# Reworking the tile loop so that each trip covers one whole batch group, with the sync engine's loads, stores and some scalar-engine waits rearranged to match

A Trainium2 kernel in raw Bass, reviewed for correctness before it was run.

## The reference

~~~python
import numpy as np
import jax
import jax.numpy as jnp
def _softmax(x, axis=-1):
    return jax.nn.softmax(x, axis=axis)
def _gelu(x):
    return jax.nn.gelu(x, approximate=True)
def _silu(x):
    return jax.nn.silu(x)
def _sigmoid(x):
    return jax.nn.sigmoid(x)
def _layernorm(x, axis=-1, eps=1e-05):
    m = jnp.mean(x, axis=axis, keepdims=True)
    v = jnp.var(x, axis=axis, keepdims=True)
    return (x - m) / jnp.sqrt(v + eps)
def _scatter_add(tgt, idx, src, axis=0):
    return tgt.at[idx].add(src)
def _segment_sum(src, seg, n):
    return jax.ops.segment_sum(src, seg, n)
kernel_name = 'mk_dlrm_tower_d1_rec_r8_e531a7'
def setup_inputs(seed: int=0):
    np.random.seed(seed)
    _w = jnp.asarray
    def _rec_inputs():
        import jax
        import jax.numpy as jnp
        _tk = jax.random.key(seed)
        dense_ctx = jax.random.normal(jax.random.fold_in(_tk, 190), (512, 16), jnp.float32)
        ids = jnp.stack([jax.random.randint(jax.random.fold_in(_tk, 200 + f), (512,), 0, v, jnp.int32) for f, v in enumerate([1250, 12500, 1250, 1000, 125000, 1000, 12500, 12500, 1000, 1250, 12500, 1250, 1000, 1250, 1000, 1000, 12500, 1250, 12500, 1250, 125000, 1000, 1000, 12500, 1000, 1250, 1250, 1250, 12500, 12500, 12500, 125000, 12500, 12500, 12500, 125000, 1000, 125000, 12500])], axis=1)
        tbl_0 = 0.05 * jax.random.normal(jax.random.fold_in(_tk, 500 + 0), (1250, 16), jnp.float32)
        tbl_1 = 0.05 * jax.random.normal(jax.random.fold_in(_tk, 500 + 1), (12500, 16), jnp.float32)
        tbl_2 = 0.05 * jax.random.normal(jax.random.fold_in(_tk, 500 + 2), (1250, 16), jnp.float32)
        tbl_3 = 0.05 * jax.random.normal(jax.random.fold_in(_tk, 500 + 3), (1000, 16), jnp.float32)
        tbl_4 = 0.05 * jax.random.normal(jax.random.fold_in(_tk, 500 + 4), (125000, 16), jnp.float32)
        tbl_5 = 0.05 * jax.random.normal(jax.random.fold_in(_tk, 500 + 5), (1000, 16), jnp.float32)
        tbl_6 = 0.05 * jax.random.normal(jax.random.fold_in(_tk, 500 + 6), (12500, 16), jnp.float32)
        tbl_7 = 0.05 * jax.random.normal(jax.random.fold_in(_tk, 500 + 7), (12500, 16), jnp.float32)
        tbl_8 = 0.05 * jax.random.normal(jax.random.fold_in(_tk, 500 + 8), (1000, 16), jnp.float32)
        tbl_9 = 0.05 * jax.random.normal(jax.random.fold_in(_tk, 500 + 9), (1250, 16), jnp.float32)
        tbl_10 = 0.05 * jax.random.normal(jax.random.fold_in(_tk, 500 + 10), (12500, 16), jnp.float32)
        tbl_11 = 0.05 * jax.random.normal(jax.random.fold_in(_tk, 500 + 11), (1250, 16), jnp.float32)
        tbl_12 = 0.05 * jax.random.normal(jax.random.fold_in(_tk, 500 + 12), (1000, 16), jnp.float32)
        tbl_13 = 0.05 * jax.random.normal(jax.random.fold_in(_tk, 500 + 13), (1250, 16), jnp.float32)
        tbl_14 = 0.05 * jax.random.normal(jax.random.fold_in(_tk, 500 + 14), (1000, 16), jnp.float32)
        tbl_15 = 0.05 * jax.random.normal(jax.random.fold_in(_tk, 500 + 15), (1000, 16), jnp.float32)
        tbl_16 = 0.05 * jax.random.normal(jax.random.fold_in(_tk, 500 + 16), (12500, 16), jnp.float32)
        tbl_17 = 0.05 * jax.random.normal(jax.random.fold_in(_tk, 500 + 17), (1250, 16), jnp.float32)
        tbl_18 = 0.05 * jax.random.normal(jax.random.fold_in(_tk, 500 + 18), (12500, 16), jnp.float32)
        tbl_19 = 0.05 * jax.random.normal(jax.random.fold_in(_tk, 500 + 19), (1250, 16), jnp.float32)
        tbl_20 = 0.05 * jax.random.normal(jax.random.fold_in(_tk, 500 + 20), (125000, 16), jnp.float32)
        tbl_21 = 0.05 * jax.random.normal(jax.random.fold_in(_tk, 500 + 21), (1000, 16), jnp.float32)
        tbl_22 = 0.05 * jax.random.normal(jax.random.fold_in(_tk, 500 + 22), (1000, 16), jnp.float32)
        tbl_23 = 0.05 * jax.random.normal(jax.random.fold_in(_tk, 500 + 23), (12500, 16), jnp.float32)
        tbl_24 = 0.05 * jax.random.normal(jax.random.fold_in(_tk, 500 + 24), (1000, 16), jnp.float32)
        tbl_25 = 0.05 * jax.random.normal(jax.random.fold_in(_tk, 500 + 25), (1250, 16), jnp.float32)
        tbl_26 = 0.05 * jax.random.normal(jax.random.fold_in(_tk, 500 + 26), (1250, 16), jnp.float32)
        tbl_27 = 0.05 * jax.random.normal(jax.random.fold_in(_tk, 500 + 27), (1250, 16), jnp.float32)
        tbl_28 = 0.05 * jax.random.normal(jax.random.fold_in(_tk, 500 + 28), (12500, 16), jnp.float32)
        tbl_29 = 0.05 * jax.random.normal(jax.random.fold_in(_tk, 500 + 29), (12500, 16), jnp.float32)
        tbl_30 = 0.05 * jax.random.normal(jax.random.fold_in(_tk, 500 + 30), (12500, 16), jnp.float32)
        tbl_31 = 0.05 * jax.random.normal(jax.random.fold_in(_tk, 500 + 31), (125000, 16), jnp.float32)
        tbl_32 = 0.05 * jax.random.normal(jax.random.fold_in(_tk, 500 + 32), (12500, 16), jnp.float32)
        tbl_33 = 0.05 * jax.random.normal(jax.random.fold_in(_tk, 500 + 33), (12500, 16), jnp.float32)
        tbl_34 = 0.05 * jax.random.normal(jax.random.fold_in(_tk, 500 + 34), (12500, 16), jnp.float32)
        tbl_35 = 0.05 * jax.random.normal(jax.random.fold_in(_tk, 500 + 35), (125000, 16), jnp.float32)
        tbl_36 = 0.05 * jax.random.normal(jax.random.fold_in(_tk, 500 + 36), (1000, 16), jnp.float32)
        tbl_37 = 0.05 * jax.random.normal(jax.random.fold_in(_tk, 500 + 37), (125000, 16), jnp.float32)
        tbl_38 = 0.05 * jax.random.normal(jax.random.fold_in(_tk, 500 + 38), (12500, 16), jnp.float32)
        _rk = jax.random.fold_in(_tk, 7)
        W_top1 = 0.05 * jax.random.normal(jax.random.fold_in(_tk, 801), (400, 512), jnp.float32)
        W_top2 = 0.0441942 * jax.random.normal(jax.random.fold_in(_tk, 802), (512, 256), jnp.float32)
        W_top3 = 0.0625 * jax.random.normal(jax.random.fold_in(_tk, 803), (256, 1), jnp.float32)
        b_top1 = jnp.zeros((512,), jnp.float32)
        b_top2 = jnp.zeros((256,), jnp.float32)
        return (dense_ctx, ids, tbl_0, tbl_1, tbl_2, tbl_3, tbl_4, tbl_5, tbl_6, tbl_7, tbl_8, tbl_9, tbl_10, tbl_11, tbl_12, tbl_13, tbl_14, tbl_15, tbl_16, tbl_17, tbl_18, tbl_19, tbl_20, tbl_21, tbl_22, tbl_23, tbl_24, tbl_25, tbl_26, tbl_27, tbl_28, tbl_29, tbl_30, tbl_31, tbl_32, tbl_33, tbl_34, tbl_35, tbl_36, tbl_37, tbl_38, W_top1, b_top1, W_top2, b_top2, W_top3)
    dense_ctx, ids, tbl_0, tbl_1, tbl_2, tbl_3, tbl_4, tbl_5, tbl_6, tbl_7, tbl_8, tbl_9, tbl_10, tbl_11, tbl_12, tbl_13, tbl_14, tbl_15, tbl_16, tbl_17, tbl_18, tbl_19, tbl_20, tbl_21, tbl_22, tbl_23, tbl_24, tbl_25, tbl_26, tbl_27, tbl_28, tbl_29, tbl_30, tbl_31, tbl_32, tbl_33, tbl_34, tbl_35, tbl_36, tbl_37, tbl_38, W_top1, b_top1, W_top2, b_top2, W_top3 = _rec_inputs()
    def _L0_rec_setup():
        import jax, jax.numpy as jnp
        import numpy as np
        B, F0, D = (256, 39, 16)
        CROSS = [128, 128, 128]
        key = jax.random.key(seed)
        k0, k1, k2, k3 = jax.random.split(key, 4)
        inputs = jax.random.normal(k0, (B, F0, D), dtype=jnp.float32)
        f0 = jax.random.normal(k1, (F0 * F0, CROSS[0]), dtype=jnp.float32) * 0.05
        f1 = jax.random.normal(k2, (CROSS[0] * F0, CROSS[1]), dtype=jnp.float32) * 0.05
        f2 = jax.random.normal(k3, (CROSS[1] * F0, CROSS[2]), dtype=jnp.float32) * 0.05
        return {'inputs': inputs, 'f0': f0, 'f1': f1, 'f2': f2}
    _L0_rec_all = _L0_rec_setup()
    _L0_rec_in = {k: v for k, v in _L0_rec_all.items() if k in ('f0', 'f1', 'f2')}
    del _L0_rec_all
    return {'dense_ctx': dense_ctx, 'ids': ids, 'tbl_0': tbl_0, 'tbl_1': tbl_1, 'tbl_2': tbl_2, 'tbl_3': tbl_3, 'tbl_4': tbl_4, 'tbl_5': tbl_5, 'tbl_6': tbl_6, 'tbl_7': tbl_7, 'tbl_8': tbl_8, 'tbl_9': tbl_9, 'tbl_10': tbl_10, 'tbl_11': tbl_11, 'tbl_12': tbl_12, 'tbl_13': tbl_13, 'tbl_14': tbl_14, 'tbl_15': tbl_15, 'tbl_16': tbl_16, 'tbl_17': tbl_17, 'tbl_18': tbl_18, 'tbl_19': tbl_19, 'tbl_20': tbl_20, 'tbl_21': tbl_21, 'tbl_22': tbl_22, 'tbl_23': tbl_23, 'tbl_24': tbl_24, 'tbl_25': tbl_25, 'tbl_26': tbl_26, 'tbl_27': tbl_27, 'tbl_28': tbl_28, 'tbl_29': tbl_29, 'tbl_30': tbl_30, 'tbl_31': tbl_31, 'tbl_32': tbl_32, 'tbl_33': tbl_33, 'tbl_34': tbl_34, 'tbl_35': tbl_35, 'tbl_36': tbl_36, 'tbl_37': tbl_37, 'tbl_38': tbl_38, 'W_top1': W_top1, 'b_top1': b_top1, 'W_top2': W_top2, 'b_top2': b_top2, 'W_top3': W_top3, 'L0_rec_f0': _L0_rec_in['f0'], 'L0_rec_f1': _L0_rec_in['f1'], 'L0_rec_f2': _L0_rec_in['f2']}
def reference(dense_ctx, ids, tbl_0, tbl_1, tbl_2, tbl_3, tbl_4, tbl_5, tbl_6, tbl_7, tbl_8, tbl_9, tbl_10, tbl_11, tbl_12, tbl_13, tbl_14, tbl_15, tbl_16, tbl_17, tbl_18, tbl_19, tbl_20, tbl_21, tbl_22, tbl_23, tbl_24, tbl_25, tbl_26, tbl_27, tbl_28, tbl_29, tbl_30, tbl_31, tbl_32, tbl_33, tbl_34, tbl_35, tbl_36, tbl_37, tbl_38, W_top1, b_top1, W_top2, b_top2, W_top3, L0_rec_f0, L0_rec_f1, L0_rec_f2):
    import jax
    import jax.numpy as jnp
    def _L0_rec_ref(inputs, f0, f1, f2):
        import jax, jax.numpy as jnp
        import numpy as np
        B, F0, D = (256, 39, 16)
        CROSS = [128, 128, 128]
        filters = [f0, f1, f2]
        x0 = inputs
        xk = inputs
        outs = []
        for W in filters:
            b, f, d = x0.shape
            g = xk.shape[1]
            z = jnp.einsum('bfd,bgd->bfgd', x0, xk).reshape(b, f * g, d)
            cur = jnp.einsum('bpd,pm->bmd', z, W)
            outs.append(cur)
            xk = cur
        result = jnp.concatenate(outs, axis=1)
        return jnp.sum(result, axis=-1)
    e = jnp.stack([tbl_0[ids[:, 0]], tbl_1[ids[:, 1]], tbl_2[ids[:, 2]], tbl_3[ids[:, 3]], tbl_4[ids[:, 4]], tbl_5[ids[:, 5]], tbl_6[ids[:, 6]], tbl_7[ids[:, 7]], tbl_8[ids[:, 8]], tbl_9[ids[:, 9]], tbl_10[ids[:, 10]], tbl_11[ids[:, 11]], tbl_12[ids[:, 12]], tbl_13[ids[:, 13]], tbl_14[ids[:, 14]], tbl_15[ids[:, 15]], tbl_16[ids[:, 16]], tbl_17[ids[:, 17]], tbl_18[ids[:, 18]], tbl_19[ids[:, 19]], tbl_20[ids[:, 20]], tbl_21[ids[:, 21]], tbl_22[ids[:, 22]], tbl_23[ids[:, 23]], tbl_24[ids[:, 24]], tbl_25[ids[:, 25]], tbl_26[ids[:, 26]], tbl_27[ids[:, 27]], tbl_28[ids[:, 28]], tbl_29[ids[:, 29]], tbl_30[ids[:, 30]], tbl_31[ids[:, 31]], tbl_32[ids[:, 32]], tbl_33[ids[:, 33]], tbl_34[ids[:, 34]], tbl_35[ids[:, 35]], tbl_36[ids[:, 36]], tbl_37[ids[:, 37]], tbl_38[ids[:, 38]]], axis=1)
    z = _L0_rec_ref(e, L0_rec_f0, L0_rec_f1, L0_rec_f2)
    z = z.reshape(z.shape[0], -1)
    h = jnp.concatenate([z, dense_ctx], axis=1)
    h = jnp.maximum(h @ W_top1 + b_top1, 0.0)
    h = jnp.maximum(h @ W_top2 + b_top2, 0.0)
    y = h @ W_top3
    return y
_drawn_inputs = setup_inputs
def setup_inputs(seed=0):
    import zlib
    import numpy as np
    out = dict(_drawn_inputs(seed))
    spreads = {'b_top1': (0.0, 0.571), 'b_top2': (0.0, 0.1)}
    factors = {'tbl_0': 4.704,
     'tbl_1': 4.91,
     'tbl_2': 4.551,
     'tbl_3': 4.716,
     'tbl_4': 4.879,
     'tbl_5': 4.936,
     'tbl_6': 4.791,
     'tbl_7': 4.743,
     'tbl_8': 4.876,
     'tbl_9': 4.394,
     'tbl_10': 4.827,
     'tbl_11': 4.77,
     'tbl_12': 4.53,
     'tbl_13': 4.608,
     'tbl_14': 4.877,
     'tbl_15': 4.873,
     'tbl_16': 5.605,
     'tbl_17': 4.876,
     'tbl_18': 5.076,
     'tbl_19': 5.292,
     'tbl_20': 4.762,
     'tbl_21': 4.645,
     'tbl_22': 4.565,
     'tbl_23': 4.86,
     'tbl_24': 4.855,
     'tbl_25': 4.538,
     'tbl_26': 4.905,
     'tbl_27': 5.127,
     'tbl_28': 4.712,
     'tbl_29': 5.127,
     'tbl_30': 5.057,
     'tbl_31': 4.163,
     'tbl_32': 4.899,
     'tbl_33': 5.108,
     'tbl_34': 4.672,
     'tbl_35': 4.995,
     'tbl_36': 4.852,
     'tbl_37': 5.084,
     'tbl_38': 5.108,
     'L0_rec_f1': 4.948,
     'L0_rec_f2': 8.0}
    for name, (base, spread) in spreads.items():
        noise = np.random.default_rng([zlib.crc32(name.encode()), seed]).standard_normal(out[name].shape)
        drawn = base * np.exp(spread * noise) if base else spread * noise
        out[name] = jnp.asarray(drawn.astype(out[name].dtype))
    for name, factor in factors.items():
        out[name] = (out[name] * factor).astype(out[name].dtype)
    return out
~~~

## The kernel before

This version passed the check below.

~~~python
from contextlib import ExitStack
import numpy as np
import concourse.bass as bass
from concourse import mybir
F32 = mybir.dt.float32
F32R = mybir.dt.float32r
I32 = mybir.dt.int32
ALU = mybir.AluOpType
ACT = mybir.ActivationFunctionType
AX_X = mybir.AxisListType.X
B = 512
F = 39
D = 16
M = 128
P = 128
FEATURES = 3 * M + 16
H1, H2 = 512, 256
COLS = 512
BLK = 8
GROUPS = B // P
TPG = 4
TILES = GROUPS * TPG
NBLK = COLS // P
LO = 64
KX = LO + F
FG = 10
ROT = 4
C0 = 7
FS = F + 1
SEL_REP = 0
SEL_A = FG
SEL_B = FG + 1
NSEL = FG + 1 + C0
SEL_COLS = NSEL * P + FS
UNITS = 2 * FG + 4
ITEMS = FG + 1 + C0
AHEAD = 4
def items_of(step):
    cross = [("L1", g) for g in range(FG)]
    if step.place == TILES - 1:
        return cross
    if step.place < 0:
        return [None] * FG + [("A", 0)] + [("B", c) for c in range(C0)]
    first = 8 if step.q == TPG - 1 else 4
    return cross[:first] + [("A", 0)] + [("B", c) for c in range(C0)] + cross[first:]
def units_of(item):
    if item is None:
        return [None, None]
    kind, n = item
    if kind == "L1":
        return [("L1", n, 0), ("L1", n, 1)]
    if kind == "B" and (n % 2 == 1 or n == C0 - 1):
        return [("L0", n // 2, 0)]
    return []
def unit_list(step):
    return [u for it in items_of(step) for u in units_of(it)]
def unit_at(step, k):
    return sum(len(units_of(it)) for it in items_of(step)[:k])
def on_pool(unit):
    kind, n, half = unit
    if kind == "L0":
        return n in (0, 2)
    return half == 0
class Step:
    def __init__(self, value, place, group):
        self.value, self.place, self.group = value, place, group
    @property
    def q(self):
        return self.place % TPG
    def back(self, n=1):
        return Step(self.value - n, self.place - n, None)
def units_through(step, u):
    return step.value * UNITS + (4 + u + 1)
def lows_through(step, u):
    while u < 0:
        step, u = step.back(), u + UNITS
    units = unit_list(step)
    pool = on_pool(units[u])
    layer0 = [("L0", n, 0) for n in range(4)]
    first = sum(on_pool(x) == pool for x in layer0)
    every = first + sum(on_pool(("L1", g, h)) == pool for g in range(FG) for h in range(2))
    here = sum(x is not None and on_pool(x) == pool for x in units[:u + 1])
    if step.place < 0:
        return pool, here
    return pool, step.value * every + (first + here)
def reps_through(step, k):
    return step.value * ITEMS + (1 + C0 + k + 1)
def products_through(step, k):
    names = items_of(step)[:k + 1]
    here = sum(it is not None and it[0] != "A" for it in names)
    if step.place < 0:
        return here
    return step.value * (ITEMS - 1) + (C0 + here)
def slot(u):
    return u % 4
def bank(k):
    return (1 + C0 + k) % 3
S_AT = {0: (1, 2, 3, 4, 5), 1: (1, 2, 3, 4, 5), 2: (1, 2, 3, 4, 5), 3: (3, 4, 5, 6, 7)}
L2_AT = (6, 8, 10)
TOP_AT = (12, 14, 16)
PREP_AT = (0, 0, 1, 2)
X0D_AT = (10, 11)
L2_CUT = (0, 13, 26, F)
LAG = 2
GATHERS = F // 3
def cross_network(nc, ids, tables, w0a, w0b, w1, w2, wt1, bt1, wt2, bt2, wt3, dense_t, selectors, identity, mask8, out):
    with ExitStack() as ctx:
        def sb(name, shape, dt=F32):
            return ctx.enter_context(nc.sbuf_tensor(name, shape, dt))
        def ps(name, shape):
            return ctx.enter_context(nc.psum_tensor(name, shape, F32))
        def sem(name):
            return ctx.enter_context(nc.semaphore(name))
        w1_hi = sb("w1_hi", [P, FG * ROT, M], F32R)
        w1_lo = sb("w1_lo", [P, FG * ROT, M], F32R)
        w0_hi = sb("w0_hi", [P, C0, M], F32R)
        w0_lo = sb("w0_lo", [P, C0, M], F32R)
        w2_sb = sb("w2_sb", [P, F, M])
        wt1_sb = sb("wt1_sb", [P, 4, H1])
        wt2_sb = sb("wt2_sb", [P, H1 // P, H2])
        wt3_sb = sb("wt3_sb", [P, H2 // P])
        bt1_sb = sb("bt1_sb", [P, H1 // P])
        bt2_sb = sb("bt2_sb", [P, H2 // P])
        sel = sb("sel", [KX, SEL_COLS], F32R)
        ident = sb("ident", [P, P])
        mask_sb = sb("mask_sb", [P, BLK])
        ids_now = sb("ids_now", [P, F], I32)
        emb = sb("emb", [P, F, D])
        x0_cols = sb("x0_cols", [KX, TPG * COLS], F32R)
        x0_last = sb("x0_last", [KX, COLS], F32R)
        x0_three = sb("x0_three", [P, COLS])
        x0_rows = sb("x0_rows", [P, TPG * NBLK, FS])
        z = sb("z", [P, 4, 2, COLS])
        z_hi = sb("z_hi", [P, 4, 2, COLS], F32R)
        z_lo = sb("z_lo", [P, 4, 2, COLS], F32R)
        x1_rot = sb("x1_rot", [P, 2, ROT, COLS])
        x2_sb = sb("x2_sb", [P, COLS])
        x2_rows = sb("x2_rows", [P, NBLK, P])
        diag = sb("diag", [P, NBLK, BLK, FS])
        s_sb = sb("s_sb", [P, FS, P])
        r0_tile = sb("r0_tile", [P, 2, NBLK * BLK])
        r0_sb = sb("r0_sb", [P, P])
        r2_sb = sb("r2_sb", [P, P])
        dense_sb = sb("dense_sb", [16, P])
        h1_sb = x2_rows
        h2_sb = sb("h2_sb", [P, H2 // P, P])
        y_sb = sb("y_sb", [1, P])
        w1_raw = s_sb
        zf = z[:, :, :, :].rearrange("p a b n -> p (a b n)")
        w0a_raw = x1_rot[:, 0, :, :].rearrange("p a n -> p (a n)")[:, 0:C0 * M].rearrange("p (c m) -> p c m", c=C0)
        w0b_raw = x1_rot[:, 0, :, :].rearrange("p a n -> p (a n)")[:, C0 * M:2 * C0 * M].rearrange("p (c m) -> p c m", c=C0)
        w0_raw = x1_rot[:, 1, :, :].rearrange("p a n -> p (a n)")[:, 0:C0 * M].rearrange("p (c m) -> p c m", c=C0)
        sel_raw = zf[0:KX, 0:SEL_COLS]
        rep = [ps(f"rep{i}", [P, COLS]) for i in range(3)]
        acc0 = ps("acc0", [P, COLS])
        acc1 = [ps(f"acc1_{i}", [P, COLS]) for i in range(2)]
        side = [ps("side_t", [P, COLS]), ps("side_s", [P, COLS])]
        ids_in = sem("ids_in")
        weights_in = sem("weights_in")
        w1_in = sem("w1_in")
        top_in = sem("top_in")
        dense_in = sem("dense_in")
        blank = sem("blank")
        w0_sum = sem("w0_sum")
        w_hi_done = sem("w_hi_done")
        w_lo_done = sem("w_lo_done")
        gathered = sem("gathered")
        prep_t = sem("prep_t")
        cols_hi = sem("cols_hi")
        cols_lo = sem("cols_lo")
        rows_t = sem("rows_t")
        rows_in = sem("rows_in")
        last_in = sem("last_in")
        rep_ready = sem("rep_ready")
        three_in = sem("three_in")
        prod = sem("prod")
        hi_done = sem("hi_done")
        lo_pool = sem("lo_pool")
        lo_dve = sem("lo_dve")
        unit_done = sem("unit_done")
        x1_in = sem("x1_in")
        x1_turned = sem("x1_turned")
        r0_done = sem("r0_done")
        r0_in = sem("r0_in")
        x2_in = sem("x2_in")
        x2_t = sem("x2_t")
        x2_rows_in = sem("x2_rows_in")
        diag_in = sem("diag_in")
        s_ready = sem("s_ready")
        s_in = sem("s_in")
        r2_ready = sem("r2_ready")
        r2_in = sem("r2_in")
        h1_ready = sem("h1_ready")
        h1_in = sem("h1_in")
        h2_ready = sem("h2_ready")
        h2_in = sem("h2_in")
        y_ready = sem("y_ready")
        y_in = sem("y_in")
        y_out = sem("y_out")
        lo_sem = {True: lo_pool, False: lo_dve}
        block = ctx.enter_context(nc.Block())
        def run_steps(eng, step_of):
            step_of(Step(0, 0, 0))
            with eng.Fori(0, GROUPS - 1) as g:
                for n in range(1, TPG + 1):
                    step_of(Step(g * TPG + n, n, g if n < TPG else g + 1))
            for t in range(TILES - TPG + 1, TILES):
                step_of(Step(t, t, GROUPS - 1))
        def wait_low(eng, step, u):
            pool, n = lows_through(step, u)
            eng.wait_ge(lo_sem[pool], n)
        @block.sync
        def _(sp):
            def turn_x1(value, b):
                sp.wait_ge(x1_in, value + 1)
                for r in range(1, ROT):
                    cut = P - 32 * r
                    sp.dma_start(x1_rot[0:cut, b, r, :], x1_rot[32 * r:P, b, 0, :]).then_inc(x1_turned, 16)
                    sp.dma_start(x1_rot[cut:P, b, r, :], x1_rot[0:32 * r, b, 0, :]).then_inc(x1_turned, 16)
            def store_y(g):
                sp.wait_ge(y_in, g + 1)
                sp.dma_start(out[bass.ds(g * P, P), :].rearrange("b o -> o b"), y_sb[:, :]).then_inc(y_out, 16)
            def load_dense(g):
                sp.dma_start(dense_sb[:, :], dense_t[:, bass.ds(g * P, P)]).then_inc(dense_in, 16)
            def load_ids(g):
                sp.dma_start(ids_now[:, :], ids[bass.ds(g * P, P), :]).then_inc(ids_in, 16)
            load_ids(0)
            sp.dma_start(sel_raw, selectors[0:KX, :]).then_inc(weights_in, 16)
            sp.dma_start(w0a_raw, w0a).then_inc(weights_in, 16)
            sp.dma_start(w0b_raw, w0b).then_inc(weights_in, 16)
            sp.dma_start(ident[:, :], identity).then_inc(weights_in, 16)
            sp.dma_start(mask_sb[:, :], mask8).then_inc(weights_in, 16)
            sp.dma_start(w1_raw[:, :, :], w1).then_inc(w1_in, 16)
            sp.dma_start(w2_sb[:, :, :], w2).then_inc(top_in, 16)
            sp.dma_start(wt1_sb[:, 0:3, :], wt1[0:3 * P, :].rearrange("(c p) n -> p c n", p=P)).then_inc(top_in, 16)
            sp.dma_start(wt1_sb[0:16, 3, :], wt1[3 * P:FEATURES, :]).then_inc(top_in, 16)
            sp.dma_start(wt2_sb[:, :, :], wt2.rearrange("(c p) n -> p c n", p=P)).then_inc(top_in, 16)
            sp.dma_start(wt3_sb[:, :], wt3).then_inc(top_in, 16)
            sp.dma_start(bt1_sb[:, :], bt1).then_inc(top_in, 16)
            sp.dma_start(bt2_sb[:, :], bt2).then_inc(top_in, 16)
            load_dense(0)
            sp.wait_ge(gathered, 16 * F)
            load_ids(1)
            turn_x1(0, 0)
            turn_x1(1, 1)
            with sp.Fori(0, GROUPS - 1) as g:
                for n in range(1, TPG + 1):
                    turn_x1(g * TPG + n + 1, (n + 1) % 2)
                    if n == TPG - 1:
                        sp.wait_ge(gathered, (g + 2) * (16 * F))
                        load_ids(g + 2)
                store_y(g)
                load_dense(g + 1)
            for t in range(TILES - TPG + 1, TILES - 1):
                turn_x1(t + 1, (t + 1) % 2)
            store_y(GROUPS - 1)
            sp.wait_ge(y_out, 16 * GROUPS)
        @block.gpsimd
        def _(pool):
            def gather(f):
                pool.indirect_dma_start(
                    out=emb[:, f, :], out_offset=None, in_=tables[f][:, :],
                    in_offset=bass.IndirectOffsetOnAxis(ap=ids_now[:, f:f + 1], axis=0),
                ).then_inc(gathered, 16)
            def low_part(step, u, unit):
                pool.wait_ge(hi_done, units_through(step, u))
                if step.place >= 0:
                    pool.wait_ge(unit_done, units_through(step, u - 4))
                s = slot(u)
                n = 1 if unit[:2] == ("L0", 3) else 2
                pool.tensor_tensor(z_lo[:, s, 0:n, :], z[:, s, 0:n, :], z_hi[:, s, 0:n, :].bitcast(F32),
                                   ALU.subtract).then_inc(lo_pool, 1)
            def one_step(step):
                todo = []
                if step.q < 3 and step.place < TILES - TPG:
                    if step.q == 0:
                        pool.wait_ge(prep_t, step.group * 4 + 4)
                        pool.wait_ge(ids_in, step.group * 16 + 32)
                    todo = list(range(step.q * GATHERS, (step.q + 1) * GATHERS))
                for u, unit in enumerate(unit_list(step)):
                    if on_pool(unit):
                        low_part(step, u, unit)
                        if todo:
                            gather(todo.pop(0))
                for f in todo:
                    gather(f)
            pool.wait_ge(ids_in, 16)
            for f in range(F):
                gather(f)
            before = Step(-1, -1, -1)
            for u in range(2 * FG, UNITS):
                unit = unit_list(before)[u]
                if on_pool(unit):
                    low_part(before, u, unit)
            run_steps(pool, one_step)
            pool.wait_ge(gathered, 16 * F * GROUPS + 16 * GATHERS)
        def block_view(ap):
            return ap.rearrange("p (k d b) -> p d k b", d=D, b=BLK)
        @block.scalar
        def _(act):
            def copy(dst, src):
                return act.activation(dst, src, ACT.Copy)
            def columns_hi(g, dq):
                act.wait_ge(prep_t, g * 4 + (dq + 1))
                copy(block_view(x0_cols[0:F, :])[:, 4 * dq:4 * dq + 4],
                     side[dq % 2][0:F, :].rearrange("p (d k b) -> p d k b", d=4, b=BLK)).then_inc(cols_hi, 1)
            def rows(g, i):
                act.wait_ge(rows_t, g * 2 + (i + 1))
                copy(x0_rows[:, 8 * i:8 * i + 8, :],
                     side[i][:, 0:8 * FS].rearrange("p (k f) -> p k f", f=FS)).then_inc(rows_in, 1)
            def three(step, k):
                act.wait_ge(rep_ready, reps_through(step, k))
                if step.place >= 0:
                    prev = step.back()
                    act.wait_ge(prod, products_through(prev, items_of(prev).index(("B", C0 - 1))))
                copy(x0_three[:, :], rep[bank(k)][:, :]).then_inc(three_in, 1)
            def high_part(step, k, u, unit):
                act.wait_ge(prod, products_through(step, k))
                if step.place >= 0:
                    act.wait_ge(unit_done, units_through(step, u - 4))
                s = slot(u)
                n = 1 if unit[:2] == ("L0", 3) else 2
                copy(z_hi[:, s, 0:n, :], z[:, s, 0:n, :]).then_inc(hi_done, 1)
            def x1_out(step, u):
                act.wait_ge(unit_done, units_through(step, u))
                if step.place >= 1:
                    act.wait_ge(prod, products_through(step.back(), ITEMS - 1))
                copy(x1_rot[:, (step.place + 1) % 2, 0, :], acc0[:, :]).then_inc(x1_in, 1)
            def x2_out(value, b):
                act.wait_ge(unit_done, value * UNITS + (4 + UNITS) if b is not None else 4 + UNITS * value + 2 * FG)
                if not (isinstance(value, int) and value == 0):
                    act.wait_ge(x2_t, value)
                copy(x2_sb[:, :], acc1[b if b is not None else value % 2][:, :]).then_inc(x2_in, 1)
            def x2_rows_out(value, after_top):
                act.wait_ge(x2_t, value + 1)
                if not (isinstance(value, int) and value == 0):
                    act.wait_ge(s_ready, value * NBLK)
                if after_top is not None:
                    act.wait_ge(h2_ready, after_top)
                copy(x2_rows[:, :, :], side[0][:, :].rearrange("p (k m) -> p k m", m=P)).then_inc(x2_rows_in, 1)
            def s_out(value, q, blk, groups_read):
                act.wait_ge(s_ready, value * NBLK + (blk + 1))
                if groups_read is not None:
                    act.wait_ge(r2_ready, groups_read)
                    act.wait_ge(h1_ready, groups_read)
                at = 32 * q + BLK * blk
                copy(s_sb[:, :, at:at + BLK],
                     side[1][:, 0:BLK * FS].rearrange("p (b f) -> p f b", f=FS)).then_inc(s_in, 1)
            def r2_out(g):
                act.wait_ge(r2_ready, g + 1)
                copy(r2_sb[:, :], side[0][:, 0:P]).then_inc(r2_in, 1)
            def h1_out(g):
                act.wait_ge(h1_ready, g + 1)
                for c in range(H1 // P):
                    act.activation(h1_sb[:, c, :], side[1][:, c * P:(c + 1) * P], ACT.Relu,
                                   bias=bt1_sb[:, c:c + 1]).then_inc(h1_in, 1)
            def h2_out(g):
                act.wait_ge(h2_ready, g + 1)
                if not (isinstance(g, int) and g == 0):
                    act.wait_ge(y_ready, g)
                for c in range(H2 // P):
                    act.activation(h2_sb[:, c, :], side[0][:, c * P:(c + 1) * P], ACT.Relu,
                                   bias=bt2_sb[:, c:c + 1]).then_inc(h2_in, 1)
            def y_out_of(g):
                act.wait_ge(y_ready, g + 1)
                if not (isinstance(g, int) and g == 0):
                    act.wait_ge(y_out, g * 16)
                copy(y_sb[:, :], side[1][0:1, 0:P]).then_inc(y_in, 1)
            def one_step(step):
                items = items_of(step)
                last = len(items) - 1
                due = {k: [] for k in range(last + 1)}
                if step.place > 0:
                    tile, q = step.value - 1, (step.q - 1) % TPG
                    due[1].append(lambda: x2_out(tile, (step.place - 1) % 2))
                    at = S_AT[step.q]
                    after_top = step.group if step.q == 1 and step.place > 1 else None
                    due[at[0] + LAG].append(lambda: x2_rows_out(tile, after_top))
                    for i in range(NBLK):
                        read = step.group if step.q == 1 and step.place > 1 else None
                        due[min(at[1 + i] + LAG, last)].append(lambda i=i, read=read: s_out(tile, q, i, read))
                if step.q == 0 and step.place > 0:
                    g = step.group - 1
                    due[L2_AT[-1] + LAG].append(lambda: r2_out(g))
                    due[TOP_AT[0] + LAG].append(lambda: h1_out(g))
                    due[TOP_AT[1] + LAG].append(lambda: h2_out(g))
                    due[min(TOP_AT[2] + LAG, last)].append(lambda: y_out_of(g))
                if step.q == 3 and step.place < TILES - 1:
                    for dq in reversed(range(4)):
                        due[PREP_AT[dq] + LAG].insert(0, lambda dq=dq: columns_hi(step.group + 1, dq))
                    for i in range(2):
                        def rows_after_diag(i=i):
                            act.wait_ge(diag_in, step.value + 1)
                            rows(step.group + 1, i)
                        due[X0D_AT[i] + LAG].append(rows_after_diag)
                if ("B", C0 - 1) in items:
                    k = items.index(("B", C0 - 1))
                    due[min(k + 1, last)].append(lambda: x1_out(step, unit_at(step, k)))
                if step.q == 2:
                    act.wait_ge(rep_ready, reps_through(step.back(), 0))
                    act.wait_ge(cols_lo, step.group * 4 + 4)
                    act.wait_ge(cols_hi, step.group * 4 + 4)
                    copy(x0_last[:, :], x0_cols[:, 3 * COLS:4 * COLS]).then_inc(last_in, 1)
                for k, item in enumerate(items):
                    if item[0] == "A":
                        three(step, k)
                    for i, unit in enumerate(units_of(item)):
                        high_part(step, k, unit_at(step, k) + i, unit)
                    for f in due[k]:
                        f()
                if step.q == 0 and step.place > 0:
                    act.wait_ge(h1_ready, step.group)
                act.wait_ge(r0_done, step.value + 1)
                copy(r0_sb[:, 32 * step.q:32 * step.q + 32], r0_tile[:, step.place % 2, :]).then_inc(r0_in, 1)
            act.wait_ge(weights_in, 80)
            copy(sel[:, :], sel_raw).then_inc(w_hi_done, 1)
            act.wait_ge(w0_sum, 1)
            copy(w0_hi[:, :, :], w0_raw).then_inc(w_hi_done, 1)
            act.wait_ge(w1_in, 16)
            copy(w1_hi[:, :, :], w1_raw[:, :, :]).then_inc(w_hi_done, 1)
            act.wait_ge(blank, 1)
            for dq in range(4):
                columns_hi(0, dq)
            for i in range(2):
                rows(0, i)
            before = Step(-1, -1, -1)
            for k, item in enumerate(items_of(before)):
                if item == ("A", 0):
                    three(before, k)
                elif item is not None:
                    for unit in units_of(item):
                        high_part(before, k, unit_at(before, k), unit)
            act.wait_ge(w_lo_done, 1)
            x1_out(before, UNITS - 1)
            run_steps(act, one_step)
            x2_out(TILES - 1, None)
            x2_rows_out(TILES - 1, None)
            for i in range(NBLK):
                s_out(TILES - 1, TPG - 1, i, None)
            r2_out(GROUPS - 1)
            h1_out(GROUPS - 1)
            h2_out(GROUPS - 1)
            y_out_of(GROUPS - 1)
        @block.vector
        def _(dve):
            def columns_lo(g, dq):
                dve.wait_ge(cols_hi, g * 4 + (dq + 1))
                d = slice(4 * dq, 4 * dq + 4)
                dve.tensor_tensor(block_view(x0_cols[LO:LO + F, :])[:, d],
                                  side[dq % 2][0:F, :].rearrange("p (d k b) -> p d k b", d=4, b=BLK),
                                  block_view(x0_cols[0:F, :].bitcast(F32))[:, d], ALU.subtract).then_inc(cols_lo, 1)
            def product(step, k, item):
                kind, n = item
                u = unit_at(step, k)
                if kind == "L1" or n % 2 == 0:
                    for i in range(2 if kind == "L1" else 1):
                        if step.place >= 0:
                            wait_low(dve, step, u + i - 4)
                dve.wait_ge(rep_ready, reps_through(step, k))
                b = bank(k)
                if kind == "L1":
                    if n == 0:
                        dve.wait_ge(x1_turned, step.value * 96 + 96)
                    s = slot(u)
                    dve.tensor_tensor(z[:, s:s + 2, :, :].rearrange("p a c n -> p (a c) n"),
                                      rep[b][:, None, :].to_broadcast([P, ROT, COLS]),
                                      x1_rot[:, step.place % 2, :, :], ALU.mult).then_inc(prod, 1)
                else:
                    if n == 0:
                        dve.wait_ge(three_in, step.value + 2)
                    dve.tensor_tensor(z[:, slot(u), n % 2, :], rep[b][:, :], x0_three[:, :],
                                      ALU.mult).then_inc(prod, 1)
            def low_parts(step, k):
                if k < 0:
                    step = step.back()
                    k += len(items_of(step))
                item = items_of(step)[k]
                for i, unit in enumerate(units_of(item)):
                    if unit is None or on_pool(unit):
                        continue
                    u = unit_at(step, k) + i
                    dve.wait_ge(hi_done, units_through(step, u))
                    if step.place >= 0:
                        dve.wait_ge(unit_done, units_through(step, u - 4))
                    s = slot(u)
                    n = 1 if unit[:2] == ("L0", 3) else 2
                    dve.tensor_tensor(z_lo[:, s, 0:n, :], z[:, s, 0:n, :], z_hi[:, s, 0:n, :].bitcast(F32),
                                      ALU.subtract).then_inc(lo_dve, 1)
            def spread_rows(step):
                dve.wait_ge(rows_in, step.group * 2 + 2)
                if step.place > 0:
                    dve.wait_ge(s_ready, step.value * NBLK)
                q = step.q
                dve.tensor_tensor(diag[:, :, :, :],
                                  x0_rows[:, 4 * q:4 * q + 4, None, :].to_broadcast([P, NBLK, BLK, FS]),
                                  mask_sb[:, None, :, None].to_broadcast([P, NBLK, BLK, FS]),
                                  ALU.mult).then_inc(diag_in, 1)
            def sum_x1(step):
                dve.wait_ge(x1_in, step.value + 2)
                if step.place >= 1:
                    dve.wait_ge(r0_in, step.value)
                b = (step.place + 1) % 2
                dve.tensor_reduce(r0_tile[:, b, :].rearrange("p (k b) -> p k b", b=BLK),
                                  x1_rot[:, b, 0, :].rearrange("p (k d b) -> p k b d", d=D, b=BLK),
                                  AX_X, ALU.add).then_inc(r0_done, 1)
            def one_step(step):
                items = items_of(step)
                last = len(items) - 1
                due = {k: [] for k in range(last + 1)}
                due[min(S_AT[step.q][4] + LAG, last)].append(lambda: spread_rows(step))
                if step.q == 3 and step.place < TILES - 1:
                    for dq in range(4):
                        due[PREP_AT[dq] + LAG].append(lambda dq=dq: columns_lo(step.group + 1, dq))
                if ("B", C0 - 1) in items:
                    due[min(items.index(("B", C0 - 1)) + LAG + 1, last)].append(lambda: sum_x1(step))
                for k, item in enumerate(items):
                    if item[0] != "A":
                        product(step, k, item)
                    if step.place > 0 or k > 0:
                        low_parts(step, k - 1)
                    for f in due[k]:
                        f()
            dve.memset(x0_cols[32:LO, :].bitcast(F32), 1.0).then_inc(blank, 1)
            dve.wait_ge(weights_in, 80)
            dve.tensor_tensor(w0_raw, w0a_raw, w0b_raw, ALU.add).then_inc(w0_sum, 1)
            dve.wait_ge(w_hi_done, 2)
            dve.tensor_tensor(w0_lo[:, :, :], w0_raw, w0_hi[:, :, :].bitcast(F32), ALU.subtract).then_inc(w_lo_done, 1)
            dve.wait_ge(w_hi_done, 3)
            dve.tensor_tensor(w1_lo[:, :, :], w1_raw[:, :, :], w1_hi[:, :, :].bitcast(F32),
                              ALU.subtract).then_inc(w_lo_done, 1)
            for dq in range(4):
                columns_lo(0, dq)
            before = Step(-1, -1, -1)
            for k, item in enumerate(items_of(before)):
                if item is not None:
                    if item[0] == "B":
                        product(before, k, item)
                    low_parts(before, k - 1)
            low_parts(before, ITEMS - 1)
            sum_x1(before)
            run_steps(dve, one_step)
            low_parts(Step(TILES - 1, TILES - 1, None), FG - 1)
        @block.tensor
        def _(pe):
            def columns_t(g, dq):
                for i in range(4):
                    mm = pe.matmul(side[dq % 2][0:F, i * P:(i + 1) * P], emb[:, :, 4 * dq + i], ident[:, :],
                                   start=True, stop=True)
                mm.then_inc(prep_t, 1)
            def rows_of(g, i):
                pe.wait_ge(cols_hi, g * 4 + 4)
                pe.wait_ge(cols_lo, g * 4 + 4)
                for k in range(8):
                    at = (8 * i + k) * P
                    mm = pe.matmul(side[i][:, k * FS:(k + 1) * FS], x0_cols[:, at:at + P], sel[:, NSEL * P:SEL_COLS],
                                   start=True, stop=True)
                mm.then_inc(rows_t, 1)
            def replicate(step, k):
                n_items = len(items_of(step))
                if k >= n_items:
                    if step.place == TILES - 1:
                        return
                    step = Step(step.value + 1, step.place + 1, None)
                    k -= n_items
                kind, n = items_of(step)[k]
                prev, j = (step, k - 3) if k >= 3 else (step.back(), k - 3 + ITEMS)
                old = items_of(prev)[j]
                if old is not None:
                    if old[0] == "A":
                        pe.wait_ge(three_in, prev.value + 2)
                    else:
                        pe.wait_ge(prod, products_through(prev, j))
                q = step.q if kind == "L1" else (step.q + 1) % TPG
                if kind == "A" and q == 0:
                    pe.wait_ge(cols_hi, step.group * 4 + 8)
                    pe.wait_ge(cols_lo, step.group * 4 + 8)
                cols = x0_last[:, :] if kind == "L1" and q == 3 else x0_cols[:, q * COLS:(q + 1) * COLS]
                which = {"L1": SEL_REP + n, "A": SEL_A, "B": SEL_B + n}[kind]
                pe.matmul(rep[bank(k)][:, :], sel[:, which * P:(which + 1) * P], cols,
                          start=True, stop=True).then_inc(rep_ready, 1)
            def contract(step, u, unit):
                kind, n, half = unit
                s = slot(u)
                if kind == "L1":
                    acc, hi, lo, first = acc1[step.place % 2], w1_hi, w1_lo, ROT * n + 2 * half
                    chunks, opens, closes = 2, first == 0, (n, half) == (FG - 1, 1)
                    if opens and step.place >= 1:
                        pe.wait_ge(x2_in, step.value - 1)
                else:
                    acc, hi, lo, first = acc0, w0_hi, w0_lo, 2 * n
                    chunks, opens, closes = min(2, C0 - first), n == 0, n == 3
                    if opens and step.place >= 0:
                        pe.wait_ge(x1_in, step.value + 1)
                pe.wait_ge(hi_done, units_through(step, u))
                for i in range(chunks):
                    pe.matmul(acc[:, :], hi[:, first + i, :], z_hi[:, s, i, :], start=opens and i == 0, stop=False)
                    pe.matmul(acc[:, :], lo[:, first + i, :], z_hi[:, s, i, :], start=False, stop=False)
                wait_low(pe, step, u)
                for i in range(chunks):
                    mm = pe.matmul(acc[:, :], hi[:, first + i, :], z_lo[:, s, i, :], start=False,
                                   stop=closes and i == chunks - 1)
                mm.then_inc(unit_done, 1)
            def x2_transpose(value):
                pe.wait_ge(x2_in, value + 1)
                for i in range(NBLK):
                    mm = pe.transpose(side[0][:, i * P:(i + 1) * P], x2_sb[:, i * P:(i + 1) * P], ident[:, :])
                mm.then_inc(x2_t, 1)
            def s_block(value, i):
                if i == 0:
                    pe.wait_ge(x2_rows_in, value + 1)
                    pe.wait_ge(diag_in, value + 1)
                else:
                    pe.wait_ge(s_in, value * NBLK + i)
                pe.matmul(side[1][:, 0:BLK * FS], x2_rows[:, i, :], diag[:, i, :, :].rearrange("p b f -> p (b f)"),
                          start=True, stop=True).then_inc(s_ready, 1)
            def layer2(g, i):
                if i == 0:
                    pe.wait_ge(s_in, g * (TPG * NBLK) + TPG * NBLK)
                    pe.wait_ge(top_in, 112)
                for f in range(L2_CUT[i], L2_CUT[i + 1]):
                    mm = pe.matmul(side[0][:, 0:P], w2_sb[:, f, :], s_sb[:, f, :], start=f == 0, stop=f == F - 1)
                if i == 2:
                    mm.then_inc(r2_ready, 1)
            def top1(g):
                pe.wait_ge(r2_in, g + 1)
                pe.wait_ge(r0_in, g * TPG + TPG)
                pe.wait_ge(dense_in, g * 16 + 16)
                for c in range(H1 // P):
                    cut = slice(c * P, (c + 1) * P)
                    for i, x in enumerate((r0_sb[:, :], s_sb[:, F, :], r2_sb[:, :])):
                        pe.matmul(side[1][:, cut], wt1_sb[:, i, cut], x, start=i == 0, stop=False)
                    mm = pe.matmul(side[1][:, cut], wt1_sb[0:16, 3, cut], dense_sb[:, :], start=False, stop=True)
                mm.then_inc(h1_ready, 1)
            def top2(g):
                pe.wait_ge(h1_in, g * 4 + 4)
                for c in range(H2 // P):
                    cut = slice(c * P, (c + 1) * P)
                    for i in range(H1 // P):
                        mm = pe.matmul(side[0][:, cut], wt2_sb[:, i, cut], h1_sb[:, i, :], start=i == 0, stop=i == 3)
                mm.then_inc(h2_ready, 1)
            def top3(g):
                pe.wait_ge(h2_in, g * 2 + 2)
                for i in range(H2 // P):
                    mm = pe.matmul(side[1][0:1, 0:P], wt3_sb[:, i:i + 1], h2_sb[:, i, :], start=i == 0, stop=i == 1)
                mm.then_inc(y_ready, 1)
            def one_step(step):
                items = items_of(step)
                jobs = {k: [] for k in range(len(items))}
                if step.q == 3 and step.place < TILES - 1:
                    g = step.group + 1
                    def prepare(dq):
                        if dq == 0:
                            pe.wait_ge(gathered, g * (16 * F) + 16 * F)
                            pe.wait_ge(x2_rows_in, step.value - 1)
                        elif dq == 1:
                            pe.wait_ge(s_in, step.value * NBLK - NBLK)
                        else:
                            pe.wait_ge(cols_lo, g * 4 + (dq - 1))
                        columns_t(g, dq)
                    for dq in range(4):
                        jobs[PREP_AT[dq]].append(lambda dq=dq: prepare(dq))
                    def tile_rows(i):
                        if i == 0:
                            pe.wait_ge(x2_rows_in, step.value)
                        else:
                            pe.wait_ge(s_in, step.value * NBLK)
                        rows_of(g, i)
                    for i in range(2):
                        jobs[X0D_AT[i]].append(lambda i=i: tile_rows(i))
                if step.place > 0:
                    tile = step.value - 1
                    at = S_AT[step.q]
                    def turn():
                        if step.q == 3 and step.place < TILES - 1:
                            pe.wait_ge(cols_lo, step.group * 4 + 7)
                        elif step.q == 1 and step.place > 1:
                            pe.wait_ge(h2_in, step.group * 2)
                        elif step.q == 0:
                            pe.wait_ge(rows_in, step.group * 2 + 2)
                        x2_transpose(tile)
                    def first_block():
                        if step.q == 3 and step.place < TILES - 1:
                            pe.wait_ge(cols_lo, step.group * 4 + 8)
                        elif step.q == 1 and step.place > 1:
                            pe.wait_ge(y_in, step.group)
                        s_block(tile, 0)
                    jobs[at[0]].append(turn)
                    jobs[at[1]].append(first_block)
                    for i in range(1, NBLK):
                        jobs[at[1 + i]].append(lambda i=i: s_block(tile, i))
                if step.q == 0 and step.place > 0:
                    g0 = step.group - 1
                    for i in range(3):
                        jobs[L2_AT[i]].append(lambda i=i: layer2(g0, i))
                    for k, f in zip(TOP_AT, (top1, top2, top3)):
                        jobs[k].append(lambda f=f: f(g0))
                if step.q == 2:
                    jobs[len(items) - AHEAD - 1].append(lambda: pe.wait_ge(last_in, step.group + 1))
                for k, item in enumerate(items):
                    replicate(step, k + AHEAD)
                    for i, unit in enumerate(units_of(item)):
                        contract(step, unit_at(step, k) + i, unit)
                    for job in jobs[k]:
                        job()
            pe.wait_ge(weights_in, 80)
            pe.wait_ge(gathered, 16 * F)
            for dq in range(4):
                if dq > 1:
                    pe.wait_ge(cols_lo, dq - 1)
                columns_t(0, dq)
            pe.wait_ge(cols_lo, 4)
            pe.wait_ge(w_hi_done, 2)
            rows_of(0, 0)
            rows_of(0, 1)
            before = Step(-1, -1, -1)
            for k in range(FG, FG + AHEAD):
                replicate(before, k)
            pe.wait_ge(w_lo_done, 2)
            for k in range(FG, ITEMS):
                if k + AHEAD < ITEMS + 3:
                    replicate(before, k + AHEAD)
                for unit in units_of(items_of(before)[k]):
                    contract(before, unit_at(before, k), unit)
            replicate(before, ITEMS + 3)
            run_steps(pe, one_step)
            x2_transpose(TILES - 1)
            for i in range(NBLK):
                s_block(TILES - 1, i)
            for i in range(3):
                layer2(GROUPS - 1, i)
            top1(GROUPS - 1)
            top2(GROUPS - 1)
            top3(GROUPS - 1)
def selector_matrices():
    s = np.zeros((F + 1, SEL_COLS), np.float32)
    for g in range(FG):
        for j in range(4):
            if 4 * g + j < F:
                s[4 * g + j, (SEL_REP + g) * P + 32 * j:(SEL_REP + g) * P + 32 * j + 32] = 1.0
    for r in range(3):
        for f in range(F):
            s[f, SEL_A * P + F * r + f] = 1.0
    for c in range(C0):
        for r in range(3):
            if 3 * c + r <= F // 2:
                for f in range(F):
                    s[(f + 3 * c + r) % F, (SEL_B + c) * P + F * r + f] = 1.0
    for f in range(FS):
        s[f, NSEL * P + f] = 1.0
    full = np.zeros((P, SEL_COLS), np.float32)
    full[0:F + 1] = s
    full[LO:LO + F] = s[0:F]
    return full
def kernel(**inputs):
    import concourse.bacc as bacc
    from concourse.bass_utils import run_bass_kernel_spmd
    f0 = np.asarray(inputs["L0_rec_f0"]).reshape(F, F, M)
    f1 = np.asarray(inputs["L0_rec_f1"]).reshape(F, M, M)
    f2 = np.asarray(inputs["L0_rec_f2"]).reshape(F, M, M)
    w0a = np.zeros((P, C0, M), np.float32)
    w0b = np.zeros((P, C0, M), np.float32)
    for c in range(C0):
        for r in range(3):
            shift = 3 * c + r
            if shift <= F // 2:
                f = np.arange(F)
                w0a[F * r:F * r + F, c] = f0[f, (f + shift) % F]
                if shift:
                    w0b[F * r:F * r + F, c] = f0[(f + shift) % F, f]
    w1 = np.zeros((P, FG * ROT, M), np.float32)
    for g in range(FG):
        for j in range(4):
            if 4 * g + j < F:
                for r in range(ROT):
                    at = 32 * ((j + r) % 4)
                    w1[32 * j:32 * j + 32, ROT * g + r] = f1[4 * g + j, at:at + 32]
    position = np.arange(P)
    mask8 = (position[:, None] % BLK == np.arange(BLK)[None, :]).astype(np.float32)
    ids = np.asarray(inputs["ids"])
    arrays = {
        "ids": np.concatenate([ids, ids[B - P:B]]),
        **{f"tbl_{f}": np.asarray(inputs[f"tbl_{f}"]) for f in range(F)},
        "w0a": w0a, "w0b": w0b, "w1": w1,
        "w2": np.ascontiguousarray(f2.transpose(1, 0, 2)),
        "W_top1": np.asarray(inputs["W_top1"]),
        "b_top1": np.ascontiguousarray(np.asarray(inputs["b_top1"]).reshape(H1 // P, P).T),
        "W_top2": np.asarray(inputs["W_top2"]),
        "b_top2": np.ascontiguousarray(np.asarray(inputs["b_top2"]).reshape(H2 // P, P).T),
        "W_top3": np.ascontiguousarray(np.asarray(inputs["W_top3"]).reshape(H2 // P, P).T),
        "dense_t": np.ascontiguousarray(np.asarray(inputs["dense_ctx"]).T),
        "selectors": selector_matrices(),
        "identity": np.eye(P, dtype=np.float32),
        "mask8": mask8,
    }
    nc = bacc.Bacc("TRN2", target_bir_lowering=False, num_devices=1)
    ap = {name: nc.dram_tensor(f"in_{name}_dram", a.shape, mybir.dt.from_np(a.dtype), kind="ExternalInput").ap()
          for name, a in arrays.items()}
    y = nc.dram_tensor("out_0_dram", (B, 1), F32, kind="ExternalOutput").ap()
    cross_network(nc, ap["ids"], [ap[f"tbl_{f}"] for f in range(F)], ap["w0a"], ap["w0b"], ap["w1"], ap["w2"],
                  ap["W_top1"], ap["b_top1"], ap["W_top2"], ap["b_top2"], ap["W_top3"], ap["dense_t"],
                  ap["selectors"], ap["identity"], ap["mask8"], y)
    r = run_bass_kernel_spmd(nc, [{f"in_{name}_dram": a for name, a in arrays.items()}], core_ids=[0])
    return r.results[0]["out_0_dram"]
~~~

## The change

The sixteen tiles were run as one peeled step, a loop straddling group boundaries and three trailing steps. They now run as an unrolled first group, a loop over the two middle groups and an unrolled last group, and the sync engine uses the same step driver as the others. This removes the surplus fourth prefetch, the padding of `ids` and the closing wait for unused gathers. Waits on the scalar engine that other ordering already implies are dropped, with the output store's completion awaited on the sync engine before the next dense load.

~~~diff
--- before.py
+++ after.py
@@ -199,14 +199,15 @@
         y_out = sem("y_out")
         lo_sem = {True: lo_pool, False: lo_dve}
         block = ctx.enter_context(nc.Block())
         def run_steps(eng, step_of):
-            step_of(Step(0, 0, 0))
-            with eng.Fori(0, GROUPS - 1) as g:
-                for n in range(1, TPG + 1):
-                    step_of(Step(g * TPG + n, n, g if n < TPG else g + 1))
-            for t in range(TILES - TPG + 1, TILES):
-                step_of(Step(t, t, GROUPS - 1))
+            for n in range(TPG):
+                step_of(Step(n, n, 0))
+            with eng.Fori(1, GROUPS - 1) as g:
+                for n in range(TPG):
+                    step_of(Step(g * TPG + n, TPG + n, g))
+            for n in range(TILES - TPG, TILES):
+                step_of(Step(n, n, GROUPS - 1))
         def wait_low(eng, step, u):
             pool, n = lows_through(step, u)
             eng.wait_ge(lo_sem[pool], n)
         @block.sync
@@ -238,22 +239,20 @@
             sp.dma_start(wt3_sb[:, :], wt3).then_inc(top_in, 16)
             sp.dma_start(bt1_sb[:, :], bt1).then_inc(top_in, 16)
             sp.dma_start(bt2_sb[:, :], bt2).then_inc(top_in, 16)
             load_dense(0)
-            sp.wait_ge(gathered, 16 * F)
-            load_ids(1)
             turn_x1(0, 0)
-            turn_x1(1, 1)
-            with sp.Fori(0, GROUPS - 1) as g:
-                for n in range(1, TPG + 1):
-                    turn_x1(g * TPG + n + 1, (n + 1) % 2)
-                    if n == TPG - 1:
-                        sp.wait_ge(gathered, (g + 2) * (16 * F))
-                        load_ids(g + 2)
-                store_y(g)
-                load_dense(g + 1)
-            for t in range(TILES - TPG + 1, TILES - 1):
-                turn_x1(t + 1, (t + 1) % 2)
+            def one_step(step):
+                if step.q == 0 and step.place < TILES - TPG:
+                    sp.wait_ge(gathered, step.group * (16 * F) + 16 * F)
+                    load_ids(step.group + 1)
+                if step.place < TILES - 1:
+                    turn_x1(step.value + 1, (step.place + 1) % 2)
+                if step.q == 0 and step.place > 0:
+                    store_y(step.group - 1)
+                    sp.wait_ge(y_out, step.group * 16)
+                    load_dense(step.group)
+            run_steps(sp, one_step)
             store_y(GROUPS - 1)
             sp.wait_ge(y_out, 16 * GROUPS)
         @block.gpsimd
         def _(pool):
@@ -292,9 +291,8 @@
                 unit = unit_list(before)[u]
                 if on_pool(unit):
                     low_part(before, u, unit)
             run_steps(pool, one_step)
-            pool.wait_ge(gathered, 16 * F * GROUPS + 16 * GATHERS)
         def block_view(ap):
             return ap.rearrange("p (k d b) -> p d k b", d=D, b=BLK)
         @block.scalar
         def _(act):
@@ -355,17 +353,13 @@
                     act.activation(h1_sb[:, c, :], side[1][:, c * P:(c + 1) * P], ACT.Relu,
                                    bias=bt1_sb[:, c:c + 1]).then_inc(h1_in, 1)
             def h2_out(g):
                 act.wait_ge(h2_ready, g + 1)
-                if not (isinstance(g, int) and g == 0):
-                    act.wait_ge(y_ready, g)
                 for c in range(H2 // P):
                     act.activation(h2_sb[:, c, :], side[0][:, c * P:(c + 1) * P], ACT.Relu,
                                    bias=bt2_sb[:, c:c + 1]).then_inc(h2_in, 1)
             def y_out_of(g):
                 act.wait_ge(y_ready, g + 1)
-                if not (isinstance(g, int) and g == 0):
-                    act.wait_ge(y_out, g * 16)
                 copy(y_sb[:, :], side[1][0:1, 0:P]).then_inc(y_in, 1)
             def one_step(step):
                 items = items_of(step)
                 last = len(items) - 1
@@ -775,11 +769,10 @@
                     at = 32 * ((j + r) % 4)
                     w1[32 * j:32 * j + 32, ROT * g + r] = f1[4 * g + j, at:at + 32]
     position = np.arange(P)
     mask8 = (position[:, None] % BLK == np.arange(BLK)[None, :]).astype(np.float32)
-    ids = np.asarray(inputs["ids"])
     arrays = {
-        "ids": np.concatenate([ids, ids[B - P:B]]),
+        "ids": np.asarray(inputs["ids"]),
         **{f"tbl_{f}": np.asarray(inputs[f"tbl_{f}"]) for f in range(F)},
         "w0a": w0a, "w0b": w0b, "w1": w1,
         "w2": np.ascontiguousarray(f2.transpose(1, 0, 2)),
         "W_top1": np.asarray(inputs["W_top1"]),
~~~

## The check

The check is the build for the chip, then a run in the instruction-level simulator with its race detector on. The run must end, and the outputs must be finite and agree with the reference within bounds. The ways it can end:

A. it passes
B. a data race: two accesses to the same memory (SBUF, PSUM or DRAM) that nothing orders, a PSUM bank conflict among them
C. a semaphore race: a wait that different increments can meet, or an increment or clear that is not ordered with a wait and can change what the wait sees
D. deadlock or hang: instructions wait on each other for ever, whether the build finds the cycle, the simulator stops, or the run times out
E. NaN or inf turns up in an output or on the way
F. wrong values: finite, but they differ from the reference by more than the check allows
G. a read of memory that was never written or still holds another tile's data, or an access out of bounds
H. the build refuses the kernel: no space, an operand or instruction that the hardware rules do not allow, or a check of the builder such as low-precision accumulation
I. the chip stops the program with an error

## The review, before the run

**Trip coverage.** `GROUPS` is 4 and `TILES` is 16. The new driver emits values 0–3, then `Fori(1, 3)` gives g = 1, 2 and values 4–11, then 12–15. In the loop `place` is 4–7, so `q` and the parity of `place` agree with `value`. `step.back()` from place 4 gives place 3, the true predecessor with the `first = 8` item order. `replicate` from place 7 sees place 8, whose items match those of both 8 and 12. No loop place reaches 15 or goes below 0, so `items_of`, `lows_through` and `products_through` give the correct totals.

**Conditions on place.** `step.q == 1 and step.place > 1` was false inside the old loop (place 1) and is now true at place 5. This adds waits on `h2_ready`, `r2_ready`, `h1_ready`, `h2_in` and `y_in` for `step.group`. All of these are met by work of step 4g, before step 4g+1, so they only add ordering.

**Constant zero.** Step 1 is now unrolled, so `pe.wait_ge(x2_in, step.value - 1)` becomes a plain wait for 0. It is trivially true, and the loop evaluated the same value before. `x2_out` and `x2_rows_out` skip their waits for tile 0, where nothing needs protecting.

**ids_now and gathers.** SP issues `load_ids(step.group + 1)` at q = 0 of groups 0, 1 and 2, after `gathered` reaches 624, 1248 and 1872. Each value is exactly the sum of gathers issued so far, since Pool needs `ids_in` at 32, 48 or 64 before issuing more. Pool gathers at places 0–2 and 4–6 only, giving 39 + 3·39 = 156 gathers and a count of 2496. PE awaits that at step 11, so removing Pool's last wait leaves nothing in flight. The largest row is 3·128 + 127 = 511, so unpadded `ids` suffices.

**Deadlock through SP.** Pool's step 0 waits for `ids_in` 32, which now follows `turn_x1(0, 0)` and `x1_in` 1. That increment needs only the four prelude units, whose low parts Pool and DVE finish before `run_steps`. At step 4g, SP first passed `turn_x1(4g)`, needing `x1_in` 4g+1 from step 4g−1. It loads ids before the next `turn_x1`, so Pool is never held by step 4g's own result. `store_y` comes after `turn_x1(4g+1)`, so step 4g+1 has its rotated rows.

**x1_rot and x1_turned.** Turns 0–15 are each issued once, 96 counts each. `x1_in` for turn v+1 is raised after ACT has consumed step v's first L1 product, which waited for turn v. Increments of two turns therefore cannot mix at one wait.

**y_sb, least trusted.** ACT no longer waits for `y_out` before rewriting `y_sb`. The chain is `store_y(g-1)`, `sp.wait_ge(y_out, step.group * 16)`, `load_dense(g)`, `dense_in` at 16g+16, `top1(g)`, `h1_ready`, `h1_in`, `top2`, `h2_in`, `top3`, `y_ready`, then `y_out_of(g)`. Every link is a semaphore wait or program order. It holds for g = 1, 2 and 3, because `load_dense(3)` is at step 12 after `y_out` 48. The final wait for 64 covers four stores.

**h2_sb.** The dropped `y_ready` wait is redundant: `y_out_of(g-1)` already waited for `y_ready` g earlier in ACT's own stream.

**dense_sb.** `load_dense(g)` follows `y_in` g, hence `top1(g-1)`. Its use is at step 4(g+1). Counts are 16, 32, 48 and 64.

**PSUM.** `acc1` alternates by place and is still guarded by `x2_in`. `side[1]` after the top layers now has the explicit `y_in` wait in the loop too. `rep` banks rotate by 18 items, a multiple of 3.

**Build.** The loop's output address uses `(g - 1) * P`, which is 0 or 128 for g = 1, 2. Program size grows from 8 to 12 step bodies per compute engine. Apart from the unpadded `ids`, shapes, dtypes and arithmetic are untouched.

A 88%, B 4%, C 2%, D 3%, E 0.3%, F 0.7%, G 0.5%, H 1.2%, I 0.3%.

Forecast: A.

## The result

The version passed the check.

## Which parts matter

Each of these was run through the same check:

- the change without its part at lines 242 to 255 (from `sp.wait_ge(gathered, 16 * F)`) of the kernel before: was refused by the build ("IndexError: For AP AP { tensor: Py(0x7fccdb534cc0), offset: Int(0), ap: BoxedI64Pairs([[39, 512], [1, 39]]), const_val: None, runtime_checks: RuntimeChecks(None), dep_tracking_offset: None }, index DynSlice(start=RuntimeValue(val=BinaryOp(left=RuntimeValue(val=BinaryOp(left=RuntimeValue(val=RegisterHandles(handles=(RegisterHandle(name="SP_SP___fori_83_i_snap_86", engine=SP),)), min_val=0, max_val=2, guaranteed_mod_val=0, out_of_modulus=1), right=RuntimeValue(val=2, min_val=2, max_val=2, guaranteed_mod_val=0, out_of_modulus=2), op=add), min_val=2, max_val")
- the change without its part at lines 296 to 296 (from `pool.wait_ge(gathered, 16 * F * GROUPS + 16 * GATHERS)`) of the kernel before: deadlocked ("DeadlockException: Deadlock detected! / simulate(): machine quiescent with 5 timeline(s) still parked — deadlock: /   core 0 I-8287: parked on SemWait { wait: SyncWait { sync_type: semaphore, id: 109, ant_name: Some("gathered"), wait_mode: sem_ge_imm, wait_value: Some(2704), wait_reg: None }, receive_overhead_ns: 8 }")
- the change without its part at lines 359 to 360 (from `if not (isinstance(g, int) and g == 0):`) of the kernel before: passed the check

## Why

**The gather count and Pool's exit.** Pool gathers under `if step.q < 3 and step.place < TILES - TPG:`. That covers places 0–2 and both loop trips' places 4–6. With the prelude it makes 39 + 3·39 = 156 gathers, so `gathered` ends at 2496. The old loop also reached place 4 on its third trip and issued 13 more, which gives 169 gathers and 2704.

The old closing wait, `pool.wait_ge(gathered, 16 * F * GROUPS + 16 * GATHERS)`, asks for exactly 2704. The run that kept it deadlocked with `wait_value: Some(2704)`. The new loop and the removal of that wait therefore belong together. Nothing is left in flight without it: PE's `pe.wait_ge(gathered, g * (16 * F) + 16 * F)` asks for 2496 with g = 3.

**The unpadded `ids`.** The new SP loads `load_ids(step.group + 1)` for groups 0, 1 and 2, so its last row is 3·128 + 127 = 511. The old SP reached `load_ids(g + 2)` with g up to 2, a start at row 512 of a 512-row tensor. The run with the old SP code was refused with an IndexError on `[[39, 512], [1, 39]]`, on an index holding a register with `max_val=2` plus 2.

**The order inside SP's step.** At q = 0 SP first waits for `gathered`, loads ids, and only then calls `turn_x1`. In Pool's code the wait for `ids_in` stands at the start of step 4g, before its low parts. In ACT's code `x1_out` of step 4g comes after the layer-0 units, which need those low parts. `turn_x1(4g+1)` waits for that `x1_out`.

If `load_ids` came after the turn, SP would wait for ACT, ACT for Pool's low parts, and Pool for ids that SP had not issued. That slip was not run.

**The `ids_now` overwrite.** SP's waits of 624, 1248 and 1872 equal all gathers issued by then, because Pool issues no more until the next ids arrive.

**The `y_sb` overwrite.** ACT no longer waits for `y_out`. SP's `sp.wait_ge(y_out, step.group * 16)` follows `store_y(step.group - 1)` in step 4g. After it SP issues `load_dense(step.group)`, which `top1` awaits through `dense_in`, and PE and ACT continue from there to `y_out_of(g)`.

A second route exists. The turns that SP issues later raise `x1_turned`, then DVE's products raise `prod`, which ACT awaits. Without the SP wait neither route would hold a wait on the store's own completion, `y_out`. That was not run.

**`h2_sb`.** `y_out_of(g-1)` already waits for `y_ready` at g earlier in ACT's stream. The run that kept the removed `y_ready` wait passed, as a redundant wait should.

**The loop's places.** `Step(g * TPG + n, TPG + n, g)` gives places 4–7, so the parity and q match values 4–11, and the `step.place > 0` jobs run on every trip. Using `n` as the place would drop the previous tile's jobs from the loop's q = 0 step. That was not run.

**Not settled.** The refused build says nothing about the new SP's ordering, since it stopped before simulation. The `y_out` wait on ACT was not restored alone, and the SP wait that replaces it was not removed. Those orderings rest on the passing run and on the counts above.

## On a chip

The pass does not show run time on a chip, where the driver change unrolls more step bodies; no measurement is shown. The Trainium skill's DMA page (DMA: Bandwidth & Descriptors) warns that a wait on a semaphore shared by several DMAs in flight can be met early by a later one; by the code, `gathered` and `x1_turned` are awaited only at totals that include every transfer issued so far, so that hazard should not arise at those waits on a chip.

## The review in hindsight

The forecast was right. One step that a run bears on was the count of gathers: "giving 39 + 3·39 = 156 gathers and a count of 2496". The run that kept Pool's closing wait agrees with it: it parked on a wait for 2704, 208 above that figure.

The row bound "3·128 + 127 = 511" was also borne out. The old SP code, with its `load_ids(g + 2)`, no longer builds against the unpadded tensor.

The claim that the dropped `y_ready` wait is redundant agrees with the run that kept it and passed, though a pass with an extra wait cannot prove redundancy by itself. The proof is the earlier wait in ACT's own stream, which the review named.

The review chose `y_sb` as the least trusted place and closed it with a complete chain through `dense_in`. It did not mention the second route through `x1_turned` and `prod`, so for `y_sb` the position of `load_dense` matters less than that chain suggests. This does not affect the conclusion, and there is no real flaw in the review.

## What to carry to other kernels

When a loop is re-cut so that it covers different trips, recount every semaphore's final total and compare it with each wait that stands after the loop. Here a leftover wait for 2704 against 2496 increments was enough to deadlock. Recompute the largest index of each dynamic slice as well, and remove padding only together with the code that reads it. When a wait moves from one engine to another, write out the chain of semaphores from the new wait to the access it protects.
